# A change to a kernel

A Trainium2 kernel in raw Bass. Each change is traced through the code before it is run; then its result is given, and at the end why.

## The inputs

From the reference program:

~~~python
kernel_name = 'mk_gps_d4_gnn_r32_71f0c4'
~~~

The reference program's inputs, by name, type and shape:

~~~text
x: float32 [625, 512]
src: int32 [10000]
dst: int32 [10000]
edge_attr_8: float32 [10000, 8]
L0_gnn_Wl0: float32 [512, 512]
L0_gnn_bl0: float32 [512]
L0_gnn_Wr0: float32 [512, 512]
L0_gnn_g0: float32 [512]
L0_gnn_b0: float32 [512]
L0_gnn_Wl1: float32 [512, 512]
L0_gnn_bl1: float32 [512]
L0_gnn_Wr1: float32 [512, 512]
L0_gnn_g1: float32 [512]
L0_gnn_b1: float32 [512]
L0_gnn_Wl2: float32 [512, 512]
L0_gnn_bl2: float32 [512]
L0_gnn_Wr2: float32 [512, 512]
L0_gnn_g2: float32 [512]
L0_gnn_b2: float32 [512]
L0_gnn_a_prelu: float32 [1]
L0_mix_w_qkv: float32 [1536, 512]
L0_mix_w_out: float32 [512, 512]
L0_mix_b_out: float32 [512]
L0_ffn_Wr0: float32 [512, 4]
L0_ffn_W1_0: float32 [4, 512, 64]
L0_ffn_b1_0: float32 [4, 64]
L0_ffn_W2_0: float32 [4, 64, 512]
L0_ffn_b2_0: float32 [4, 512]
L0_ffn_Wr1: float32 [512, 8]
L0_ffn_W1_1: float32 [8, 512, 64]
L0_ffn_b1_1: float32 [8, 64]
L0_ffn_W2_1: float32 [8, 64, 512]
L0_ffn_b2_1: float32 [8, 512]
L1_gnn_W_self1: float32 [512, 512]
L1_gnn_W_neigh1: float32 [512, 512]
L1_gnn_b1: float32 [512]
L1_gnn_W_self2: float32 [512, 512]
L1_gnn_W_neigh2: float32 [512, 512]
L1_gnn_b2: float32 [512]
L1_mix_W_in: float32 [512, 512]
L1_mix_b_in: float32 [512]
L1_mix_Wq: float32 [64, 32]
L1_mix_Wk: float32 [64, 32]
L1_mix_Wv: float32 [64, 64]
L1_mix_W_out: float32 [512, 512]
L1_mix_b_out: float32 [512]
L1_ffn_W_f: float32 [1024, 512]
L1_ffn_b_f: float32 [512]
L1_ffn_W_i: float32 [1024, 512]
L1_ffn_b_i: float32 [512]
L1_ffn_W_c: float32 [1024, 512]
L1_ffn_b_c: float32 [512]
L1_ffn_W_o: float32 [1024, 512]
L1_ffn_b_o: float32 [512]
L2_gnn_Wq: float32 [512, 512]
L2_gnn_bq: float32 [512]
L2_gnn_Wk: float32 [512, 512]
L2_gnn_bk: float32 [512]
L2_gnn_Wv: float32 [512, 512]
L2_gnn_bv: float32 [512]
L2_gnn_Wo: float32 [512, 512]
L2_gnn_bo: float32 [512]
L2_mix_w_qkv: float32 [512, 1536]
L2_mix_w_proj: float32 [512, 512]
L2_mix_b_proj: float32 [512]
L2_ffn_gate_w: float32 [8, 512]
L2_ffn_w1: float32 [8, 512, 128]
L2_ffn_b1: float32 [8, 128]
L2_ffn_w2: float32 [8, 128, 512]
L2_ffn_b2: float32 [8, 512]
L2_ffn_sw1: float32 [512, 512]
L2_ffn_sb1: float32 [512]
L2_ffn_sw2: float32 [512, 512]
L2_ffn_sb2: float32 [512]
L3_gnn_W1: float32 [512, 256]
L3_gnn_b1: float32 [256]
L3_gnn_W2: float32 [256, 512]
L3_gnn_b2: float32 [512]
L3_gnn_Wg: float32 [512, 256]
L3_gnn_att_src: float32 [2, 128]
L3_gnn_att_dst: float32 [2, 128]
L3_gnn_bias_g: float32 [256]
L3_gnn_W3: float32 [256, 512]
L3_gnn_b3: float32 [512]
L3_mix_Wq: float32 [512, 512]
L3_mix_bq: float32 [512]
L3_mix_Wk: float32 [512, 512]
L3_mix_bk: float32 [512]
L3_mix_Wv: float32 [512, 512]
L3_mix_bv: float32 [512]
L3_mix_Wo: float32 [512, 512]
L3_mix_bo: float32 [512]
L3_mix_gamma: float32 [512]
L3_mix_beta: float32 [512]
L3_ffn_router_w: float32 [512, 8]
L3_ffn_router_b: float32 [8]
L3_ffn_Wi: float32 [8, 512, 2048]
L3_ffn_Wh: float32 [8, 512, 2048]
L3_ffn_b: float32 [8, 2048]
L3_ffn_Wo: float32 [8, 512, 512]
L3_ffn_bo: float32 [8, 512]
~~~

## The kernel

This version passes the check below. Parts that the changes do not touch are left out, as marked.

~~~python
from contextlib import ExitStack
import concourse.bass as bass
from concourse import mybir
F32 = mybir.dt.float32
BF16 = mybir.dt.bfloat16
F16 = mybir.dt.float16
I32 = mybir.dt.int32
U32 = mybir.dt.uint32
ALU = mybir.AluOpType
ACT = mybir.ActivationFunctionType
AX_X = mybir.AxisListType.X
LAST = 8
DONE = {1: "L0.done", 2: "F1.y", 3: "L1.done", 4: "L1f.hs", 5: "L2.done", 6: "L2f.eo1", 7: "L3.done", 8: "L3f.y7"}
N = 625
NT = 5
R = N // NT
D = 512
KC = D // 128
E = 10000
ET = 80
EP = E // ET
H = 8
# ... lines 23 to 28 stand in the diff
GX_FROM = (0, 40, 80, 120, 160, 202, 244, 286, 326, 366, 406, 448, 490, 532, 574, 616, N)
GX_STEPS = 42
GX_TILES = len(GX_FROM) - 1
GX_BASE = GX_FROM[:-2] + (N - GX_STEPS,)
GX_LEN = tuple(b - a for a, b in zip(GX_FROM[:-2], GX_FROM[1:-1])) + (GX_STEPS,)
GX_HOMES = 14
ROWS = {
    1: ["L0_gnn_bl0", "L0_gnn_g0", "L0_gnn_b0", "L0_gnn_bl1", "L0_gnn_g1", "L0_gnn_b1",
        "L0_gnn_bl2", "L0_gnn_g2", "L0_gnn_b2", "L0_mix_b_out"],
    2: ["L0_ffn_b1_0", "L0_ffn_b1_1"],
    3: ["L1_gnn_b1", "L1_gnn_b2", "L1_mix_b_out"],
    5: ["L2_gnn_bv", "L2_gnn_bo", "L2_mix_b_proj"],
    6: ["L2_ffn_sb2"],
    7: ["L3_gnn_b3", "L3_mix_bk", "L3_mix_bv", "L3_mix_bo", "L3_mix_gamma", "L3_mix_beta",
        "L3_gnn_bias_g", "L3_gnn_att_src", "L3_gnn_att_dst"],
    8: ["L3_ffn_router_b"],
}
ROW_HALVES = sorted(ROWS)
NROWS = max(len(x) for x in ROWS.values())
EBIAS = {2: ["L0_ffn_b2_0", "L0_ffn_b2_1"], 6: ["L2_ffn_b2"], 8: ["L3_ffn_bo"]}
COLS = [("L1_mix_b_in", 4),
        ("L2_ffn_b1", 8), ("L2_ffn_sb1", 4), ("L3_gnn_b1", 2), ("L3_gnn_b2", 4), ("L3_mix_bq", 4),
        ("L3_ffn_b", 128), ("L2_gnn_bq", 4), ("L2_gnn_bk", 4), ("a_prelu", 1)]
COL_AT, _n = {}, 0
for _name, _k in COLS:
    COL_AT[_name] = _n
    _n += _k
NCOLS = _n
WEIGHTS = [
    ("L0_gnn_Wl0", 4, 512, "L0.conv0"), ("L0_gnn_Wr0", 4, 512, "L0.conv0"),
    ("L0_wq", 4, 512, "L0.q"), ("L0_wk", 4, 512, "L0.k"), ("L0_wv", 4, 512, "L0.v"),
    ("L0_gnn_Wl1", 4, 512, "L0.conv1"), ("L0_gnn_Wr1", 4, 512, "L0.conv1"),
    ("L0_gnn_Wl2", 4, 512, "L0.conv2"), ("L0_gnn_Wr2", 4, 512, "L0.conv2"),
    ("L0_wo", 4, 512, "L0.out"),
    ("L0_ffn_W1_0", 4, 256, "F0.h"), ("L0_ffn_W2_0", 2, 512, "F0.y"),
    ("L0_ffn_W1_1", 4, 512, "F1.h"), ("L0_ffn_W2_1", 4, 512, "F1.y"),
# ... lines 65 to 68 left out
    ("L1_wx_i", 4, 512, "L1f.gx"), ("L1_wx_f", 4, 512, "L1f.gx"),
    ("L1_wx_o", 4, 512, "L1f.gx"), ("L1_wx_c", 4, 512, "L1f.gx"),
# ... lines 71 to 87 left out
TILES = [
# ... lines 89 to 103 left out
    ("L1f.xnT", 5, "A", 4), ("sort.ind", 1, "V", 4), ("sort.deg", 1, "V", 4), ("L1f.gx", 20, "V", 4), ("L1f.hs", 5, "V", 4),
# ... lines 105 to 121 left out
MADE = [
# ... lines 123 to 129 left out
    ("L0.xn", 5, 1), ("L0f.xn", 5, 2), ("L1.xn", 5, 3), ("L1f.xn", 5, 4), ("L2.xn", 5, 5), ("L2f.xn", 5, 6),
# ... lines 131 to 136 left out
    ("sort.srcdeg", 1, 4), ("L1f.scaled", 8, 4), ("L1f.halfbias", 1, 4),
    ("L1f.gxhi", 20, 4), ("L1f.gxrest", 20, 4), ("L1f.gxmid", 20, 4), ("L1f.gxlow", 20, 4), ("sort.offs", 2, 4), ("sort.place", 2, 4), ("sort.table", 1, 4),
# ... lines 139 to 150 left out
def network(nc, io, last):
    tiles = [t for t in TILES if t[3] <= last]
    first, evac_at, evacs = {}, {}, {"A": 0, "V": 0}
    g = 0
    for name, k, who, _ in tiles:
        first[name] = (g, k)
# ... lines 157 to 161 left out
    for name, k, half in MADE:
        if half <= last:
# ... lines 164 to 167 left out
    weights = [w for w in WEIGHTS if halves[w[3]] <= last]
    weight_at = {w[0]: n for n, w in enumerate(weights)}
    with ExitStack() as ctx:
        def sb(name, shape, dt=F32):
            return ctx.enter_context(nc.sbuf_tensor(name, shape, dt))
        def sem(name):
            return ctx.enter_context(nc.semaphore(name))
        PS = ctx.enter_context(nc.psum_tensor("PS", [128, SLOTS, 1024], F32))
        PSF = PS[:, :, :].rearrange("p s n -> p (s n)")
        ring = sb("ring", [128, RING, 2048])
        BUF = sb("BUF", [128, 10 * 2560])
        X = sb("X", [128, NT, D])
# ... lines 180 to 206 left out
        ls_pr = sb("ls_pr", [128, 2, 4])
        ls_c = sb("ls_c", [128, 2, 2])
        ls_th = sb("ls_th", [128, 2, 2])
        ls_turn = sb("ls_turn", [128, 2, 8, 32])
        pick = sb("pick", [128, N], BF16)
        picked = sb("picked", [128, 1], BF16)
        def B(n, count=1):
            return BUF[:, n * 2560:(n + count) * 2560]
        def rowsof(ap, w=D):
            return ap[0:R, 0:NT * w].rearrange("p (t f) -> p t f", t=NT)
        def colsof(ap, k=KC):
            return ap[:, 0:k * N].rearrange("p (c n) -> p c n", c=k)
        tile_full = sem("tile_full")
        evac = {"A": sem("evacuated_by_act"), "V": sem("evacuated_by_dve")}
        made_sem = {kind: sem(kind + "_ready") for kind in made_n}
        weight_in = [sem(f"weight_in{s}") for s in range(RING)]
        consts_in = sem("consts_in")
        blocks_in = sem("blocks_in")
        x_in = sem("x_in")
        edges_in = sem("edges_in")
        rows_in = sem("rows_in")
        ebias_in = sem("ebias_in")
        out_done = sem("out_done")
        dve_step = sem("dve_step")
        act_step = sem("act_step")
        pool_step = sem("pool_step")
        l1_hot = sem("l1_hot")
        l1_used = sem("l1_used")
        ls_full = [sem(f"ls_full{f}") for f in range(2)]
        ls_turned = [sem(f"ls_turned{f}") for f in range(2)]
        ls_turned_o = [sem(f"ls_turned_o{f}") for f in range(2)]
        ls_sig = [sem(f"ls_sig{f}") for f in range(2)]
        ls_out_gate = [sem(f"ls_out_gate{f}") for f in range(2)]
        ls_prod = [sem(f"ls_prod{f}") for f in range(2)]
        ls_cell = [sem(f"ls_cell{f}") for f in range(2)]
# ... lines 242 to 248 stand in the diff
        bias_in = sem("bias_in")
        gx_out = [sem(f"gx_out{u}") for u in range(2)]
        gx_first = sem("gx_first")
        gx_rest = sem("gx_rest")
        gx_late = sem("gx_late")
        ls_kept = sem("ls_kept")
        rk_keys = sem("rk_keys")
        rk_far = sem("rk_far")
        rk_hot = sem("rk_hot")
        rk_cum = sem("rk_cum")
        rk_pos = sem("rk_pos")
        rk_put = sem("rk_put")
        rk_all = sem("rk_all")
        attr_in = sem("attr_in")
        pad_out = sem("pad_out")
        scattered = [[sem(f"scattered{k}_{u}") for u in range(2)] for k in range(3)]
        sorted1_in = sem("sorted1_in")
        sorted_in = sem("sorted_in")
        dense_filled = sem("dense_filled")
        carry_out = sem("carry_out")
        carry_in = sem("carry_in")
        dense_in = [sem("dense_in0"), sem("dense_in1")]
        at_score = sem("at_score")
        at_biased = sem("at_biased")
        at_max = sem("at_max")
        at_exp = sem("at_exp")
        at_turned = sem("at_turned")
        at_copied = sem("at_copied")
        at_y = sem("at_y")
        sorted1_d = nc.dram_tensor("edges_by_dst", (E, 10), F32).ap()
        sorted_d = nc.dram_tensor("edges_by_cell", (E + 2, 10), F32).ap()
        dense_d = nc.dram_tensor("cell_bias", (N * N + E, H), F32).ap()
        carry_d = [nc.dram_tensor(f"carry{k}", (EP, 16), F32).ap() for k in range(2)]
        gx_d = nc.dram_tensor("gate_inputs", (N, 3, 4 * D), BF16).ap()
        state_d = [nc.dram_tensor(f"state{k}", (H, EP + 1), F32).ap() for k in range(2)]
        block = ctx.enter_context(nc.Block())
        def full(stage, i):
            return tile_full, first[stage][0] + i + 1
        def evacd(stage, i=None):
            g0, k = first[stage]
            who, n = evac_at[g0 + (k - 1 if i is None else i)]
            return evac[who], n
# ... lines 291 to 294 left out
        def slot(stage, i):
            return PS[:, (first[stage][0] + i) % SLOTS, :]
        def bank(stage, i):
            return slot(stage, i)[:, 0:512]
        def half_done(half):
            return evacd(DONE[half]) if DONE[half] in first else made(DONE[half])
# ... lines 301 to 308 left out
        def took(ins, stage, i):
            emitted[stage] = emitted.get(stage, 0) + 1
            assert emitted[stage] == i + 1
            ins.then_inc(evac[evac_at[first[stage][0] + i][0]], 1)
# ... lines 313 to 388 left out
        ls_sum = [[PS[:, 2 * u, 512 * f:512 * f + 256] for f in range(2)] for u in range(2)]
        gx_bias = BUF[:, 15360:15360 + 4 * D]
        gx_x = BUF[:, 17408:17408 + 4 * D].rearrange("p (u n) -> p u n", u=4)
        gx_parts = [BUF[:, 19456 + 3072 * u:22528 + 3072 * u].bitcast(BF16).rearrange("p (k n) -> p k n", k=3)
# ... lines 393 to 396 left out
        def gx_load(eng, g, signal):
            k = 3 * GX_LEN[g]
            eng.dma_start(BUF[:, gx_at[g % GX_HOMES]:gx_at[g % GX_HOMES] + 1024].bitcast(BF16)[0:k, :],
                          gx_d[GX_BASE[g]:GX_BASE[g] + GX_LEN[g], :, :].rearrange("t k c -> (t k) c")).then_inc(signal, 16)
        @block.sync
        def _(sp):
            with nc.allow_non_contiguous_dma("layouts"):
                sp.dma_start(src_i[0:EP, :, :], io["edges"]).then_inc(edges_in, 16)
                sp.dma_start(X[0:R, :, :], io["x"].rearrange("(t p) f -> p t f", p=R)).then_inc(x_in, 16)
                sp.dma_start(cols[:, :], io["cols"]).then_inc(consts_in, 16)
                sp.dma_start(wr[:, :, :, :], io["routers"]).then_inc(consts_in, 16)
                def sort_transfers():
                    sp.wait_ge(*made("sort.fill"))
                    for t in range(NT):
                        sp.dma_start(dense_d[t * R * N:(t + 1) * R * N, :].rearrange("c h -> (c h)").rearrange(
                                         "(r j w) -> r j w", r=R, j=10),
                                     far[0:R, :].unsqueeze(1).to_broadcast([R, 10, 500])).then_inc(dense_filled, 16)
                    for u in range(2):
                        sp.wait_ge(scattered[0][u], 8 * ET)
                    sp.dma_start(table[0:EP, :, :], sorted1_d.rearrange("(t p) c -> p t c", p=EP)).then_inc(sorted1_in, 16)
                    sp.wait_ge(pad_out, 32)
                    sp.wait_ge(rk_all, 2 * ET)
                    for u in range(2):
                        sp.wait_ge(scattered[1][u], 8 * ET)
                    sp.dma_start(sorted_e[0:EP, 1:ET + 1, :],
                                 sorted_d[1:E + 1, :].rearrange("(p t) c -> p t c", t=ET)).then_inc(sorted_in, 16)
                    sp.dma_start(sorted_e[0:EP, 0, :],
                                 sorted_d[0:E, :].rearrange("(p t) c -> p t c", t=ET)[:, 0, :]).then_inc(sorted_in, 16)
                    sp.dma_start(sorted_e[0:EP, ET + 1, :],
                                 sorted_d[2:E + 2, :].rearrange("(p t) c -> p t c", t=ET)[:, ET - 1, :]).then_inc(sorted_in, 16)
                    for k in range(2):
                        sp.wait_ge(*made("sort.car", k + 1))
                        sp.dma_start(carry_d[k], carry[k]).then_inc(carry_out, 16)
                        sp.wait_ge(carry_out, 32 * k + 16)
                        sp.dma_start(turned[k][0], carry_d[k][:, 0:H].rearrange("p h -> h p")).then_inc(carry_in, 16)
                        if k == 0:
                            sp.dma_start(turned[k][1], carry_d[k][:, H:H + 1].rearrange("p h -> h p").to_broadcast([H, EP])
                                         ).then_inc(carry_in, 16)
                        else:
                            sp.dma_start(turned[k][1], carry_d[k][:, H:2 * H].rearrange("p h -> h p")).then_inc(carry_in, 16)
                        sp.wait_ge(*made("sort.state", k + 1))
                        sp.dma_start(state_d[k], state[k]).then_inc(carry_out, 16)
                        sp.wait_ge(carry_out, 32 * k + 32)
                        sp.dma_start(came[k], state_d[k][:, 0:EP].rearrange("h p -> p h")).then_inc(carry_in, 16)
# ... lines 441 to 453 stand in the diff
                    if name == "L2_wq":
                        sp.wait_ge(*full("L1.out", NT - 1))
                        for q in range(4):
                            sp.dma_start(ls_w[:, q, :, :], io["L1_wh"][:, q, :, :]).then_inc(wh_in, 16)
                        gate_inputs()
                    if name == "L2_gnn_Wk":
                        sort_transfers()
                    if n >= RING:
                        old = weights[n - RING][3]
# ... lines 463 to 471 stand in the diff
            st.done(nc.gpsimd.memset(ident[:, :], 0.0))
            st.done(nc.gpsimd.memset(ones[:, :], 1.0))
            st.done(nc.gpsimd.memset(row_stage[0:1, :], -1.0))
            st.done(nc.gpsimd.memset(ctxd[:, :, :], 0.0))
            st.done(nc.gpsimd.memset(ksd[:, :, :], 0.0))
            st.done(nc.gpsimd.iota(iota[:, :], [[1, N]], base=0, channel_multiplier=0,
                                   allow_small_or_imprecise_dtypes=True))
            st.done(nc.gpsimd.iota(rev8[:, :], [[-1, 8]], base=8, channel_multiplier=0,
                                   allow_small_or_imprecise_dtypes=True))
            st.after()
            pool.dma_start(sorted_d[0:1, :], row_stage[0:1, :]).then_inc(pad_out, 16)
            pool.dma_start(sorted_d[E + 1:E + 2, :], row_stage[0:1, :]).then_inc(pad_out, 16)
            make(nc.gpsimd.affine_select(out=ident[:, :], in_=ident[:, :], compare_op=ALU.not_equal, fill=1.0,
                                         base=0, pattern=[[-1, 128]], channel_multiplier=1), "pre.consts")
            def mins(layer):
                tq, tk = colsof(tmpB), rowsof(tmpB)
                for c in range(KC):
                    pool.wait_ge(*evacd(layer + ".q", c))
                    make(nc.gpsimd.tensor_scalar(tq[:, c, :], qT[:, c, :], 0.0, None, ALU.min), layer + ".qmin")
                pool.wait_ge(*made(layer + ".qfm"))
                for t in range(NT):
                    pool.wait_ge(*evacd(layer + ".k", t))
                    make(nc.gpsimd.tensor_scalar(tk[:, t, :], kR[:, t, :], 0.0, None, ALU.min), layer + ".kmin")
            def load_rows(half):
                if half > 1:
                    pool.wait_ge(*half_done(half - 1))
                k = len(ROWS[half]) * D
                j = ROW_HALVES.index(half)
                pool.dma_start(rows[:, :, :].rearrange("p a b -> p (a b)")[:, 0:k],
                               io["rows"][j:j + 1, 0:k].to_broadcast([128, k])).then_inc(rows_in, 16)
                if half in EBIAS:
                    j = sorted(EBIAS).index(half)
                    pool.dma_start(eb[:, :, :], io["ebias"][j]).then_inc(ebias_in, 16)
            load_rows(1)
            rk = nc.gpsimd
            mins("L0")
            if last >= 2:
                load_rows(2)
            if last >= 3:
                st.done(nc.gpsimd.memset(duo[:, :], 0.0))
                st.after()
                with nc.allow_non_contiguous_dma("blocks"):
                    for h in range(2):
                        p = 64 * h
                        pool.dma_start(bdq[p:p + 64, 32 * h:32 * h + 32], io["L1_mix_Wq"]).then_inc(blocks_in, 16)
                        for c in range(2):
                            pool.dma_start(bdk[p:p + 64, c, 64 * c + 32 * h:64 * c + 32 * h + 32],
                                           io["L1_mix_Wk"]).then_inc(blocks_in, 16)
                        pool.dma_start(bdv[p:p + 64, p:p + 64], io["L1_mix_Wv"]).then_inc(blocks_in, 16)
                load_rows(3)
            if last >= 4:
                pool.wait_ge(*half_done(3))
                pool.dma_start(gx_bias, io["gx_bias"].to_broadcast([128, 4 * D])).then_inc(bias_in, 16)
                st.done(nc.gpsimd.memset(pick[:, :], 1.0))
                st.done(nc.gpsimd.memset(rest, 1.0))
                st.done(nc.gpsimd.memset(tri, 1.0))
                st.done(nc.gpsimd.memset(row0, 0.0))
                make(nc.gpsimd.memset(far, -BIG), "sort.fill")
                st.after()
                st.done(nc.gpsimd.memset(row0[0:1, :], 1.0))
                st.done(nc.gpsimd.affine_select(out=tri, in_=tri, compare_op=ALU.is_gt, fill=0.0, base=0,
                                                pattern=[[1, EP]], channel_multiplier=-1))
                st.done(nc.gpsimd.affine_select(out=rest, in_=rest, compare_op=ALU.is_gt, fill=0.0, base=1,
                                                pattern=[[-1, EP]], channel_multiplier=1))
                for g in range(GX_TILES):
                    a, b, s0 = GX_FROM[g], GX_FROM[g + 1], GX_FROM[g] - GX_BASE[g]
                    st.done(nc.gpsimd.affine_select(out=pick[:, a:b], in_=pick[:, a:b], compare_op=ALU.is_gt, fill=0.0,
                                                    base=1 - 3 * s0, pattern=[[-3, b - a]], channel_multiplier=1))
                st.after()
                for g in range(GX_TILES):
                    a, b, s0 = GX_FROM[g], GX_FROM[g + 1], GX_FROM[g] - GX_BASE[g]
                    ins = nc.gpsimd.affine_select(out=pick[:, a:b], in_=pick[:, a:b], compare_op=ALU.is_gt, fill=0.0,
                                                  base=3 + 3 * s0, pattern=[[3, b - a]], channel_multiplier=-1)
                    if g < GX_TILES - 1:
                        st.done(ins)
                    else:
                        make(ins, "sort.consts")
                pool.wait_ge(bias_in, 16)
                make(nc.gpsimd.tensor_scalar(gx_bias[:, 0:3 * D], gx_bias[:, 0:3 * D], 0.5, None, ALU.mult), "L1f.halfbias")
                pool.wait_ge(*evacd("L1f.gx"))
                pool.dma_start(attr[0:EP, :], io["attr"]).then_inc(attr_in, 16)
                def scatter_all(k, to, at, row):
                    for i in range(ET):
                        u = i % 2
                        pool.wait_ge(ls_turned[1], LS_SCATTER[k] + i + 1)
                        if i >= 2:
                            pool.wait_ge(scattered[k][u], 16 * (i // 2))
                        pool.indirect_dma_start(to, bass.IndirectOffsetOnAxis(ap=at[0:EP, i:i + 1], axis=0),
                                                row[0:EP, i, :], None).then_inc(scattered[k][u], 16)
# ... lines 561 to 568 stand in the diff
                pool.wait_ge(*made("sort.place", 1))
                pool.wait_ge(*made("sort.table"))
                scatter_all(0, sorted1_d, place, table)
                pool.wait_ge(*made("sort.place", 2))
                scatter_all(1, sorted_d, place, table)
                pool.wait_ge(dense_filled, 16 * NT)
                make(nc.gpsimd.iota(e_far, [[1, ET]], base=N * N, channel_multiplier=ET,
                                    allow_small_or_imprecise_dtypes=True), "sort.far")
                pool.wait_ge(*made("sort.cell"))
                scatter_all(2, dense_d, e_cell, e_bias)
            if last >= 5:
                load_rows(5)
                mins("L2")
                for t in range(NT):
                    if t == 0:
                        pool.wait_ge(*evacd("L2.num"))
                    elif t == 1:
                        pool.wait_ge(*full("L2.oT", NT - 1))
                    else:
                        pool.wait_ge(at_biased, H * (t - 1))
                    pool.dma_start(dense[t % 2].rearrange("p c h -> p (c h)"),
                                   dense_d[t * R * N:(t + 1) * R * N, :].rearrange("(r c) h -> r (c h)", r=R)
                                   ).then_inc(dense_in[t % 2], 16)
            if last >= 6:
                load_rows(6)
            if last >= 7:
                load_rows(7)
                pool.wait_ge(*made("L3.sd"))
                mins("L3")
            if last >= 8:
                load_rows(8)
        @block.tensor
        def _(pe):
            def begin(stage, i):
                g = first[stage][0] + i
                if g >= SLOTS:
                    who, n = evac_at[g - SLOTS]
# ... lines 606 to 748 left out
            if last >= 2:
# ... lines 750 to 757 left out
            if last >= 3:
# ... lines 759 to 810 left out
                                  for t in range(NT)])
                ins.then_inc(tile_full, 1)
                pe.wait_ge(*made("L1.kvd"))
                pe.wait_ge(*evacd("L1.kv"))
                pe.wait_ge(*evacd("L1.qT"))
                for t in range(NT):
                    o = begin("L1.num", t)
                    for g2 in range(2):
                        ins = nc.tensor.matmul(o[0:R, 256 * g2:256 * g2 + 256], mqT[:, g2, t * R:(t + 1) * R],
                                               kvd[:, g2, :], start=True, stop=True)
                    ins.then_inc(tile_full, 1)
                turn_rows("L1.oT", rowsof(B(8)), lambda t: pe.wait_ge(*evacd("L1.num", t)))
                pe.wait_ge(*evacd("L1.oT"))
                pe.wait_ge(*weight_ready("L1_mix_W_out"))
                dense_rows("L1.out", [(colsof(B(9)), weight("L1_mix_W_out"))])
            if last >= 4:
                turn_rows("L1f.xnT", xn, lambda t: pe.wait_ge(*made("L1f.xn", t + 1)))
                o = begin("sort.ind", 0)
                for a, b in ((0, 512), (512, N)):
                    ins = mm_all(o[0:R, a:b], [(ones[0:R, 0:R], AC[0:R, t, a:b]) for t in range(NT)])
                ins.then_inc(tile_full, 1)
                o = begin("sort.deg", 0)
                pe.wait_ge(*made("sort.srcdeg"))
                for t in range(NT):
                    ins = nc.tensor.matmul(o[0:R, 128 * t:128 * t + R], small[0:R, t:t + 1].to_broadcast([R, R]),
                                           ident[0:R, 0:R], start=True, stop=True)
                ins.then_inc(tile_full, 1)
                for gname in "oifc":
                    pe.wait_ge(*weight_ready("L1_wx_" + gname))
                for t in range(NT):
                    pe.wait_ge(*evacd("L1f.xnT", t))
                    for j, gname in enumerate("oifc"):
                        o = begin("L1f.gx", 4 * t + j)
                        mm_all(o[0:R, 0:D], [(lx[:, c, t * R:(t + 1) * R], weight("L1_wx_" + gname)[:, c, :])
                                             for c in range(KC)]).then_inc(tile_full, 1)
                pe.wait_ge(*evacd("L1f.gx"))
# ... lines 847 to 853 stand in the diff
                        for q in range(4):
                            nc.tensor.matmul(ls_sum[u][f][32 * q:32 * q + 1, :], picked[0:k, :],
                                             gx_tile[g][0:k, q, 2 * f:2 * f + 2, :, :].rearrange("p u j n -> p j u n"),
                                             start=True, stop=False, skip_group_check=True)
                    def add(f, c):
                        for q in range(4):
                            ins = nc.tensor.matmul(ls_sum[u][f][32 * q:32 * q + 1, :].rearrange("p (j n) -> p j n", j=4),
                                                   ls_hid[:, c:c + 1], ls_half[:, q, c, :, f, :],
                                                   start=False, stop=(c == KC - 1), skip_group_check=True)
                        return ins
                    pe.wait_ge(ls_picked, t + 1)
                    seed(0)
                    seed(1)
                    pe.wait_ge(ls_h[0], t * 2 + 1)
                    add(0, 0)
                    add(1, 0)
                    pe.wait_ge(ls_h[0], t * 2 + 2)
                    add(0, 1)
                    pe.wait_ge(ls_h[1], t * 2 + 1)
                    add(0, 2)
                    pe.wait_ge(ls_h[1], t * 2 + 2)
                    add(0, 3).then_inc(ls_full[0], 1)
                    add(1, 1).then_inc(ls_used, 1)
                    add(1, 2)
                    add(1, 3).then_inc(ls_full[1], 1)
                def stretches(a, b):
                    for g in range(GX_TILES):
                        lo, hi = max(a, GX_FROM[g]), min(b, GX_FROM[g + 1])
                        if lo < hi:
                            yield lo, hi, g
                def gx_ready(lo, g):
                    if lo == GX_FROM[g]:
                        if g == 0:
                            pe.wait_ge(gx_first, 3 * 16)
                        if g == 3:
                            pe.wait_ge(gx_rest, 16 * (GX_HOMES - 3))
# ... lines 890 to 932 left out
                for t in range(NT):
                    o = begin("L1f.hs", t)
# ... lines 935 to 938 left out
            if last >= 5:
# ... lines 940 to 1003 left out
            if last >= 6:
# ... lines 1005 to 1028 left out
            if last >= 7:
# ... lines 1030 to 1082 left out
            if last >= 8:
# ... lines 1084 to 1101 left out
        def _(act):
# ... lines 1103 to 1151 left out
            if last >= 2:
# ... lines 1153 to 1156 left out
                copy_rows("F0.y", lambda t: rowsof(B(4))[:, t, :])
                copy_turned("F1.xT", colsof(B(5)))
                exp_small("F1", 8)
                copy_probs("F1.pT", 8)
                copy_turned("F1.hT", colsof(B(3), 4), 4)
            if last >= 3:
                copy_turned("L1.xnT", xnT)
                copy_cols("L1.agg0", lambda c: agT[:, c, :], KC)
                act.wait_ge(consts_in, 2 * 16)
                cb = COL_AT["L1_mix_b_in"]
                copy_cols("L1.xm", lambda c: colsof(B(6))[:, c, :], KC, ACT.Identity,
                          bias=lambda c: cols[:, cb + c:cb + c + 1])
                mqR, mkT = rowsof(B(7), 256), colsof(B(8), 2)
                mkR = B(7)[0:R, 1280:2560].rearrange("p (t f) -> p t f", t=NT)
                for t in range(NT):
                    act.wait_ge(*evacd("L1.mq", t))
                    make(nc.scalar.activation(mqR[:, t, :], mqR[:, t, :], ACT.Exp), "L1.pexp")
                copy_cols("L1.mk", lambda c: mkT[:, c, :], 2)
                copy_rows("L1.mv", lambda t: rowsof(B(9))[:, t, :])
                act.wait_ge(*made("L1.kneg"))
                for c in range(2):
                    make(nc.scalar.activation(mkT[:, c, :], mkT[:, c, :], ACT.Exp, bias=small[:, 12 + c:13 + c],
                                              accum_out=small[:, 14 + c:15 + c]), "L1.kexps")
                copy_turned("L1.hT", hT)
                copy_cols("L1.agg1", lambda c: agT[:, c, :], KC)
                copy_turned("L1.qT", colsof(B(6), 2), 2)
                copy_rows("L1.kR", lambda t: mkR[:, t, :], 256)
                copy_rows("L1.num", lambda t: rowsof(B(8))[:, t, :])
                copy_turned("L1.oT", colsof(B(9)))
            if last >= 4:
                copy_turned("L1f.xnT", lx)
                def gx_mid(i):
                    t, j = i // 4, i % 4
                    act.wait_ge(*made("L1f.gxrest", i + 1))
                    make(nc.scalar.activation(gx_parts[t % 2][0:R, 1, D * j:D * j + D], gx_x[0:R, i % 4, :], ACT.Copy),
                         "L1f.gxmid")
# ... lines 1193 to 1199 stand in the diff
                    if i:
                        gx_mid(i - 1)
                    if i == 8:
                        act.wait_ge(wh_in, 64)
                    if 8 <= i < 16 and i % 2 == 0:
                        q = (i - 8) // 2
                        make(nc.scalar.activation(ls_w[:, q, :, 0:384], ls_w[:, q, :, 0:384], ACT.Copy, scale=0.25), "L1f.scaled")
                        make(nc.scalar.activation(ls_w[:, q, :, 384:512], ls_w[:, q, :, 384:512], ACT.Copy, scale=0.5), "L1f.scaled")
                gx_mid(4 * NT - 1)
                def gates(f, t):
                    act.wait_ge(ls_turned[f], t + 1)
                    nc.scalar.activation(ls_gate[:, f, 0:6], ls_turn[:, f, 2:8, 0], ACT.Tanh).then_inc(ls_sig[f], 1)
                    act.wait_ge(ls_turned_o[f], t + 1)
                    nc.scalar.activation(ls_gate[:, f, 8:10], ls_turn[:, f, 0:2, 0], ACT.Tanh).then_inc(ls_out_gate[f], 1)
                def cell(f, t):
                    act.wait_ge(ls_prod[f], t + 1)
                    for c in range(2):
                        nc.scalar.activation(ls_th[:, f, c:c + 1], ls_pr[:, f, c:c + 1], ACT.Tanh, scale=0.5,
                                             bias=ls_pr[:, f, 2 + c:3 + c]).then_inc(ls_tanh[f], 1)
                def keep(t):
                    act.wait_ge(ls_h[1], t * 2 + 4)
                    nc.scalar.activation(ls_out[:, :, bass.ds(t, 1)].rearrange("p c o -> p (c o)"), ls_hid[:, :],
                                         ACT.Copy).then_inc(ls_kept, 1)
                def pick_step(t):
                    act.wait_ge(ls_full[0], t)
                    nc.scalar.activation(picked[:, :], pick[:, bass.ds(t, 1)], ACT.Copy).then_inc(ls_picked, 1)
                def step(t, last=False):
                    if not last:
                        pick_step(t + 1)
                    gates(0, t)
                    cell(0, t)
                    gates(1, t)
                    cell(1, t)
                    keep(t)
                act.wait_ge(*made("sort.consts"))
                nc.scalar.activation(picked[:, :], pick[:, 0:1], ACT.Copy).then_inc(ls_picked, 1)
# ... lines 1236 to 1274 left out
            if last >= 5:
# ... lines 1276 to 1305 left out
            if last >= 6:
# ... lines 1307 to 1313 left out
            if last >= 7:
# ... lines 1315 to 1342 left out
            if last >= 8:
# ... lines 1344 to 1355 left out
        def _(dve):
# ... lines 1357 to 1389 left out
            Xr = X[0:R, :, :]
# ... lines 1391 to 1592 left out
            if last >= 2:
# ... lines 1594 to 1603 left out
            if last >= 3:
# ... lines 1605 to 1652 left out
            if last >= 4:
# ... lines 1654 to 1656 left out
                norm_x("L1f")
# ... lines 1658 to 1675 left out
                    st.after()
                    st.done(V.tensor_copy(offs_i, offs))
                    st.after()
                    st.done(V.tensor_scalar(offs_i, offs_i, 8, 8, ALU.logical_shift_right, ALU.logical_shift_left))
                    st.after()
                    st.done(V.tensor_copy(offs_hi[k], offs_i))
                    st.after()
                    make(V.tensor_tensor(offs_lo[k], offs, offs_hi[k], ALU.subtract), "sort.offs")
                    dve.wait_ge(*made("sort.offs", k + 1))
                def gx_rest_of(i):
                    t, j = i // 4, i % 4
                    dve.wait_ge(*made("L1f.gxhi", i + 1))
                    make(V.tensor_tensor(gx_x[0:R, i % 4, :], gx_x[0:R, i % 4, :], gx_parts[t % 2][0:R, 0, D * j:D * j + D],
                                         ALU.subtract), "L1f.gxrest")
                def gx_low(i):
                    t, j = i // 4, i % 4
                    dve.wait_ge(*made("L1f.gxmid", i + 1))
                    make(V.tensor_tensor(gx_parts[t % 2][0:R, 2, D * j:D * j + D], gx_x[0:R, i % 4, :],
                                         gx_parts[t % 2][0:R, 1, D * j:D * j + D], ALU.subtract), "L1f.gxlow")
                dve.wait_ge(*made("L1f.halfbias"))
                for i in range(4 * NT):
                    t, j = i // 4, i % 4
                    dve.wait_ge(*full("L1f.gx", i))
                    if i >= 4:
                        dve.wait_ge(*made("L1f.gxlow", i - 3))
                    o, b = bank("L1f.gx", i)[0:R, :], gx_bias[0:R, D * j:D * j + D]
                    if j < 3:
                        ins = V.scalar_tensor_tensor(gx_x[0:R, i % 4, :], o, 0.5, b, ALU.mult, ALU.add)
                    else:
                        ins = V.tensor_tensor(gx_x[0:R, i % 4, :], o, b, ALU.add)
                    took(ins, "L1f.gx", i)
                    if i == 5:
                        offsets(0, cnt_dst)
                    if i == 9:
                        offsets(1, cnt)
                    if i >= 1:
                        gx_rest_of(i - 1)
                    if i >= 2:
                        gx_low(i - 2)
                gx_rest_of(4 * NT - 1)
                gx_low(4 * NT - 2)
                gx_low(4 * NT - 1)
                def rank_place(i, u):
                    dve.wait_ge(rk_hot, i + 1)
                    dve.wait_ge(rk_cum, i + 1)
                    V.tensor_tensor_reduce(out=junk, in0=hot_rank[u], in1=PS[0:EP, 1, 0:N], scale=1.0, scalar=0.0,
                                           op0=ALU.mult, op1=ALU.add, accum_out=small[0:EP, 42 + u:43 + u]).then_inc(rk_pos, 1)
                def rank_put(i, u):
                    dve.wait_ge(rk_pos, i + 1)
                    V.tensor_copy(place_f[0:EP, bass.ds(i, 1)], small[0:EP, 42 + u:43 + u]).then_inc(rk_put, 1)
                def turn(f, t, u):
                    dve.wait_ge(ls_full[f], t + 1)
                    V.transpose(ls_turn[:, f, 2:8, :], ls_sum[u][f][:, 64:256].rearrange("p (g n) -> p g n", g=6)
                                ).then_inc(ls_turned[f], 1)
                def turn_o(f, t, u):
                    dve.wait_ge(ls_full[f], t + 1)
                    V.transpose(ls_turn[:, f, 0:2, :], ls_sum[u][f][:, 0:64].rearrange("p (g n) -> p g n", g=2)
                                ).then_inc(ls_turned_o[f], 1)
                def product(f, t):
                    dve.wait_ge(ls_sig[f], t + 1)
                    dve.wait_ge(ls_state[f], t + 1)
                    V.scalar_tensor_tensor(ls_pr[:, f, :], ls_gate[:, f, 0:4], 1.0, ls_gate[:, f, 4:8],
                                           ALU.add, ALU.mult).then_inc(ls_prod[f], 1)
                def cell(f, t):
                    dve.wait_ge(ls_prod[f], t + 1)
                    V.scalar_tensor_tensor(ls_c[:, f, :], ls_pr[:, f, 0:2], 0.5, ls_pr[:, f, 2:4],
                                           ALU.mult, ALU.add).then_inc(ls_cell[f], 1)
                def halve(f, t):
                    dve.wait_ge(ls_cell[f], t + 1)
                    V.tensor_scalar(ls_gate[:, f, 6:8], ls_c[:, f, :], 0.5, None, ALU.mult).then_inc(ls_state[f], 1)
                def hidden(f, c, t):
                    if c == 0:
                        dve.wait_ge(ls_out_gate[f], t + 1)
                    if (f, c) == (0, 0):
                        dve.wait_ge(ls_kept, t + 1)
                        dve.wait_ge(ls_used, t + 1)
                    dve.wait_ge(ls_tanh[f], t * 2 + (c + 1))
                    V.scalar_tensor_tensor(ls_hid[:, 2 * f + c:2 * f + c + 1], ls_gate[:, f, 8 + c:9 + c], 1.0,
                                           ls_th[:, f, c:c + 1], ALU.add, ALU.mult).then_inc(ls_h[f], 1)
                def step(t, u, between=None):
                    turn(0, t, u)
                    turn_o(0, t, u)
                    product(0, t)
                    cell(0, t)
                    hidden(0, 0, t)
                    turn(1, t, u)
                    hidden(0, 1, t)
                    turn_o(1, t, u)
                    halve(0, t)
                    product(1, t)
                    cell(1, t)
                    if between:
                        between()
# ... lines 1769 to 1777 stand in the diff
                            step(it * 4 + (t0 + 2 * u), 0)
                            rank_place(it * 2 + (ET * k + u), u)
                            step(it * 4 + (t0 + 2 * u + 1), 1, lambda: rank_put(it * 2 + (ET * k + u), u))
                def steps(a, b):
                    with dve.Fori(0, (b - a) // 2) as it:
                        for u in range(2):
                            step(it * 2 + (a + u), u)
                    if (b - a) % 2:
                        step(b - 1, 0)
                def shared(ap):
                    return ap.unsqueeze(1).to_broadcast([EP, H, ap.shape[1]])
                def spread_out(ap):
                    return ap.unsqueeze(2).to_broadcast([EP, H, ET])
                V.tensor_copy(keys[0:EP, 0:ET], ids[0:EP, 1, :]).then_inc(rk_keys, 1)
                rank_pass(0, 0)
                dve.wait_ge(rk_put, ET)
                dve.wait_ge(attr_in, 16)
                make(V.tensor_copy(place[0:EP, :], place_f[0:EP, 0:ET]), "sort.place")
                st.done(V.tensor_copy(table[0:EP, :, 0:2], ids[0:EP, :, :].rearrange("p j t -> p t j")))
                st.after()
                make(V.tensor_copy(table[0:EP, :, 2:10], attr[0:EP, :].rearrange("p (t c) -> p t c", c=8)), "sort.table")
                steps(2 * ET, LS_B)
                dve.wait_ge(sorted1_in, 16)
                V.tensor_copy(keys[0:EP, ET:2 * ET], table[0:EP, :, 0]).then_inc(rk_keys, 1)
                rank_pass(1, LS_B)
                dve.wait_ge(rk_put, 2 * ET)
                make(V.tensor_scalar(place[0:EP, :], place_f[0:EP, ET:2 * ET], 1.0, None, ALU.add), "sort.place")
                steps(LS_B + 2 * ET, LS_Q[0])
                dve.wait_ge(sorted_in, 48)
                st.done(V.scalar_tensor_tensor(e_key, sorted_e[0:EP, :, 0], float(N), sorted_e[0:EP, :, 1], ALU.mult, ALU.add))
                st.done(V.tensor_copy(by_head(eb_h), sorted_e[0:EP, 1:ET + 1, 2:10].rearrange("p t h -> p h t")))
                st.done(V.memset(e_zero, 0.0))
                st.after()
                st.done(V.tensor_tensor(e_same, e_key[:, 1:ET + 2], e_key[:, 0:ET + 1], ALU.is_equal))
                st.after()
                st.done(V.tensor_scalar(e_pen, e_same, 1.0, BIG, ALU.subtract, ALU.mult))
# ... lines 1814 to 1872 left out
                for t in range(NT):
                    dve.wait_ge(*full("L1f.hs", t))
                    took(V.scalar_tensor_tensor(Xr[:, t, :], bank("L1f.hs", t)[0:R, :], 0.5, Xr[:, t, :],
                                                ALU.mult, ALU.add), "L1f.hs", t)
                    dve.wait_ge(*evacd("L1f.hs", t))
                    measure(Xr, t)
            if last >= 5:
# ... lines 1880 to 1915 left out
            if last >= 6:
# ... lines 1917 to 1945 left out
            if last >= 7:
# ... lines 1947 to 2040 left out
            if last >= 8:
# ... lines 2042 to 2072 left out
        for name, k in [m[:2] for m in MADE if m[2] <= last] + [t[:2] for t in tiles]:
            assert emitted.get(name, 0) == k, name
def kernel(**inputs):
# ... lines 2076 to 2146 left out
    io, fed = {}, {}
    for name, v in arrays.items():
        v = np.ascontiguousarray(v)
        fed["in_" + name] = v
        io[name] = nc.dram_tensor("in_" + name, v.shape, mybir.dt.from_np(v.dtype), kind="ExternalInput").ap()
    io["out"] = nc.dram_tensor("result", (N, D), F32, kind="ExternalOutput").ap()
    network(nc, io, LAST)
    r = run(nc, [fed], core_ids=[0])
    return r.results[0]["result"]
~~~

## The check

Each version is built for the chip and then run in the instruction-level simulator with its race detector on. The run must end, and the outputs must be finite and agree with the reference within bounds. A version can fail by a data race, a semaphore race, a deadlock, NaN or inf, wrong values, a read of memory that it has not written, or a refusal by the build. The simulator fills memory that was never written with NaN and refuses most reads of bytes that still belong to an earlier tile.

## Change 1, to the kernel above

~~~diff
--- before.py
+++ after.py
@@ -23,6 +23,7 @@
 BIG = 1.0e30
 RING = 4
 SLOTS = 4
+ROW_SPLIT = ((0, 112), (112, R))
 LS_B = 250
 LS_Q = (498, 508, 518, 528, 538)
 LS_SCATTER = (2 * ET, LS_B + 2 * ET, LS_Q[4])
@@ -242,7 +243,6 @@
         ls_tanh = [sem(f"ls_tanh{f}") for f in range(2)]
         wh_in = sem("wh_in")
         ls_h = [sem(f"ls_h{f}") for f in range(2)]
-        ls_blank = sem("ls_blank")
         ls_used = sem("ls_used")
         ls_picked = sem("ls_picked")
         ls_state = [sem(f"ls_state{f}") for f in range(2)]
@@ -441,13 +441,15 @@
                 def gate_inputs():
                     for t in range(NT):
                         sp.wait_ge(*made("L1f.gxlow", 4 * t + 4))
-                        sp.dma_start(gx_d[t * R:(t + 1) * R, :, :], gx_parts[t % 2][0:R, :, :]).then_inc(gx_out[t % 2], 16)
+                        for a, b in ROW_SPLIT:
+                            sp.dma_start(gx_d[t * R + a:t * R + b, :, :], gx_parts[t % 2][a:b, :, :]
+                                         ).then_inc(gx_out[t % 2], 16)
                         if t == 0:
-                            sp.wait_ge(gx_out[0], 16)
+                            sp.wait_ge(gx_out[0], 32)
                             for g in range(3):
                                 gx_load(sp, g, gx_first)
-                    sp.wait_ge(gx_out[0], 48)
-                    sp.wait_ge(gx_out[1], 32)
+                    sp.wait_ge(gx_out[0], 96)
+                    sp.wait_ge(gx_out[1], 64)
                     for g in range(3, GX_HOMES):
                         gx_load(sp, g, gx_rest)
                 for n, (name, k, w, user) in enumerate(weights):
@@ -463,9 +465,11 @@
                         sp.wait_ge(*full(old, first[old][1] - 1))
                     sp.dma_start(ring[:, n % RING, 0:k * w].rearrange("p (k w) -> p k w", k=k),
                                  io[name]).then_inc(weight_in[n % RING], 16)
-            sp.wait_ge(*half_done(last))
-            sp.dma_start(io["out"].rearrange("(t p) f -> p t f", p=R), X[0:R, :, :]).then_inc(out_done, 16)
-            sp.wait_ge(out_done, 16)
+            for t in range(NT):
+                sp.wait_ge(*evacd("L3f.y7", t))
+                for a, b in ROW_SPLIT:
+                    sp.dma_start(io["out"][t * R + a:t * R + b, :], X[a:b, t, :]).then_inc(out_done, 16)
+            sp.wait_ge(out_done, 32 * NT)
         @block.gpsimd
         def _(pool):
             st = Steps(pool, pool_step)
@@ -561,8 +565,8 @@
                     for u in range(2):
                         pool.wait_ge(scattered[k][u], 8 * ET)
                 pool.wait_ge(pad_out, 32)
-                pool.wait_ge(gx_out[0], 48)
-                pool.wait_ge(gx_out[1], 32)
+                pool.wait_ge(gx_out[0], 96)
+                pool.wait_ge(gx_out[1], 64)
                 pool.wait_ge(ls_turned[1], GX_FROM[2] + 2)
                 for g in range(GX_HOMES, GX_TILES):
                     gx_load(pool, g, gx_late)
@@ -847,7 +851,6 @@
                 pe.wait_ge(*made("L1f.scaled"))
                 pe.wait_ge(*made("sort.offs", 1))
                 pe.wait_ge(*made("sort.consts"))
-                pe.wait_ge(ls_blank, 4)
                 def step(t, u, g):
                     def seed(f):
                         k = 3 * GX_LEN[g]
@@ -1193,7 +1196,7 @@
                 for i in range(4 * NT):
                     t, j = i // 4, i % 4
                     if t >= 2 and j == 0:
-                        act.wait_ge(gx_out[t % 2], 16 * (t // 2))
+                        act.wait_ge(gx_out[t % 2], 32 * (t // 2))
                     act.wait_ge(*evacd("L1f.gx", i))
                     make(nc.scalar.activation(gx_parts[t % 2][0:R, 0, D * j:D * j + D], gx_x[0:R, i % 4, :], ACT.Copy),
                          "L1f.gxhi")
@@ -1769,9 +1772,6 @@
                     hidden(1, 0, t)
                     hidden(1, 1, t)
                     halve(1, t)
-                for u in range(2):
-                    for f in range(2):
-                        V.memset(ls_sum[u][f], 0.0).then_inc(ls_blank, 1)
                 def rank_pass(k, t0):
                     with dve.Fori(0, ET // 2) as it:
                         for u in range(2):
~~~

### Trace

1. Hunks in order.
   - `ROW_SPLIT = ((0, 112), (112, R))` is a new constant, with R = 625 // 5 = 125.
   - The semaphore `ls_blank` is no longer allocated.
   - `gate_inputs` stores each t in two DMAs from `gx_parts[t % 2]`. Its waits on `gx_out` become 32, 96 and 64.
   - The final output goes from one DMA of `X` to ten, each pair behind `evacd("L3f.y7", t)`. The end wait is `32 * NT`.
   - The pool waits on `gx_out` become 96 and 64.
   - The tensor engine loses `pe.wait_ge(ls_blank, 4)`.
   - The scalar engine waits for `32 * (t // 2)` instead of `16 * (t // 2)`.
   - The vector engine loses four memsets of `ls_sum[u][f]`, in slots 0 and 2 of `PS`, columns 0:256 of both banks.

2. `ROW_SPLIT` geometry. The pieces are 0:112 (112 rows) and 112:125 (13 rows), which together cover 125 rows with no overlap. In DRAM, `gx_d[t * R + a:t * R + b]` gives rows 0..111 and 112..124 for t=0, rows 250..361 and 362..374 for t=2, and up to row 624 for t=4. Source and destination shapes are [112, 3, 2048] and [13, 3, 2048], both BF16. A DMA may start at partition 112, and dim 0 carries the partitions. Legal.

3. `gx_out` counts. u=0 is used by t=0, 2, 4, giving 3·32 = 96. u=1 is used by t=1, 3, giving 64. The sync and pool waits use exactly 96 and 64, so they are reached only when every piece has landed.

4. Can the partial wait of 32 be met by the wrong increments? At t=2, j=0 the scalar engine waits for `gx_out[0]` ≥ 32. The t=2 stores are issued only after `made("L1f.gxlow", 12)`, and that needs `gxhi` of t=2, which follows this wait. So only t=0's two DMAs can have contributed, and 32 is their full sum. The Trainium skill's DMA page warns that two DMAs in flight on one semaphore make intermediate counts meaningless; here only the full sum of the pair is awaited. At t=3 the wait is 32 on `gx_out[1]`, with only t=1's pair issued. At t=4 it is 64 on `gx_out[0]`, from t=0 and t=2. The sync wait of 32 after t=0 is met by the same pair. The buffers are protected as well: `gxmid` and `gxlow` of t=2 follow its `gxhi`.

5. `gx_first` loads. Tile g covers GX_FROM rows 0..40, 40..80 and 80..120, all inside t=0 (0..124). They are read after both pieces landed, since the 32 wait comes first.

6. Output. `evacd("L3f.y7", t)` yields the semaphore and count of tile t's evacuation, and `DONE[8]` names the same stage. The old wait, `half_done(8)`, was the last tile's count. Ten DMAs of 16 give 160 = 32·5. A possible hazard is that `X[:, t, :]` is written again after its `took`; the lines of that stage (2042 to 2072) are left out. The L1f analogue writes `Xr[:, t, :]` in the `took` instruction itself, and the stage name as last-done marker fits that. No printed line shows a later write.

7. Removal of `ls_blank`: ordering first. The wait held the tensor engine until the vector engine had blanked the banks. What now orders `seed` after old readers of slots 0 and 2? `pe.wait_ge(*evacd("L1f.gx"))` covers twenty tiles, i.e. five uses of each of four slots, all taken by the vector engine, so the earlier contents are consumed. `turn` waits on `ls_full[f]`. No other wait names `ls_blank` in the printed lines, so there is no deadlock or dangling name.

8. Accumulation without the memset. `seed` has `start=True`, which clears the bits of the bank in the quadrant and overwrites. For q = 0..3 it writes partition 32q, columns 0:256 of its bank. Later `add` matmuls use `start=False` on the same columns and accumulate. So partitions 0, 32, 64 and 96 are right without any zeroing.

9. Who reads the rest? `V.transpose(ls_turn[:, f, 2:8, :], ls_sum[u][f][:, 64:256]...)` takes all 128 partitions, and `turn_o` takes columns 0:64 of all 128. The matmuls write only four of those partitions. The other 124 were given 0.0 by the removed memset. Question: does any earlier write leave them defined?

10. Bank 0 (f=0): `L1f.gx` writes `o[0:R, 0:D]`, so partitions 0..124 of columns 0:512 in every slot hold gate data. Partitions 125..127 depend on earlier column-layout stages such as `L1f.xnT` or the `L1.agg` tiles, whose columns on 128 partitions would cover 0:256. Probably defined, with several such tiles over four slots.

11. Bank 1 (f=1): `ls_sum[u][1]` is columns 512:768 of slots 0 and 2. Printed writers that reach past 512 are `sort.ind` with `(512, N)`, i.e. columns 512..624 on 125 partitions, and `sort.deg` with `128 * t + R`, ending at 637 on 125 partitions. Column-layout stages end at N = 625. Row stages use `bank`, 512 wide. `L1.num` stops at 512. So columns 637..767 have no printed writer outside partitions 32q. The rank results sit in slot 1 (`PS[0:EP, 1, 0:N]`), also ending at 625. Other stages are left out, but their writes together would have to cover the rest of columns 512..767 on all 128 partitions in both slots.

12. First trip: t=0, u=0. After `ls_full[1]` reaches 1, `turn(1, 0, 0)` reads columns 576:768 of slot 0 on partitions 0..127. At columns 640..767, partition 125 for instance has never been written, so it holds the simulator's NaN. u=1 does the same in slot 2 at t=1.

13. Does the NaN matter to values? The transpose works on 32×32 blocks, so column 0 of each output block comes from row 32q. `gates` reads only `ls_turn[:, f, 2:8, 0]` and `ls_turn[:, f, 0:2, 0]`. So the NaN stays in unused columns and the result would be numerically right. The check, however, also fails a read of memory not written, and the transpose does read it.

14. Weighing. The DMA splitting, the counts and the ordering close. The removed memsets were the only printed writer of most of the bank 1 area that `turn` reads. The forecast is a failure at the first `turn(1, ...)`, as a read of never-written PSUM. Reporting of the same event as NaN on the way comes second. A pass remains possible if an unseen stage filled the columns or if the unused NaN is tolerated.

Verdict before the run: it reads memory that it has not written, or goes out of bounds (chance of passing: 20 in 100).

### Result

The version read memory that it had not written, or went out of bounds.

~~~text
RuntimeError: Attempt to read data for psum tensor PS (id: 1) accessed memory that's partially uninitialized
~~~

## Trying a fix

Steps 11 and 12 found it: the message names `PS` as partially uninitialized but gives no address, so the first failing transpose is not identified. The fault is the removed `V.memset(ls_sum[u][f], 0.0)`; its `ls_blank` handshake must return too, ordering the fills before `seed`.

~~~diff
--- before.py
+++ after.py
@@ -244,4 +244,5 @@
         wh_in = sem("wh_in")
         ls_h = [sem(f"ls_h{f}") for f in range(2)]
+        ls_blank = sem("ls_blank")
         ls_used = sem("ls_used")
         ls_picked = sem("ls_picked")
@@ -852,4 +853,5 @@
                 pe.wait_ge(*made("sort.offs", 1))
                 pe.wait_ge(*made("sort.consts"))
+                pe.wait_ge(ls_blank, 4)
                 def step(t, u, g):
                     def seed(f):
@@ -1773,4 +1775,7 @@
                     hidden(1, 1, t)
                     halve(1, t)
+                for u in range(2):
+                    for f in range(2):
+                        V.memset(ls_sum[u][f], 0.0).then_inc(ls_blank, 1)
                 def rank_pass(k, t0):
                     with dve.Fori(0, ET // 2) as it:
~~~

Four memsets again fill all 128 partitions of both halves in slots 0 and 2, and the wait for 4 puts them before the matmuls, so each transpose reads written words. The row split stays in place, with its counts of 32, 64, 96 and 160. The remaining risk is a fault that the early stop hid, chiefly a write to `X` in a left-out line after a tile's `L3f.y7` count. The new counts look consistent, so a pass is likely. Chance of passing: 90 in 100.

The patched version passed the check.

The run confirms that with the four memsets and the wait back, the check passes; it was not run on a chip. It also passes the row split with its counts. The patch cures the fault and gives up one part of the change, the removal of `ls_blank` and its fills. It does not show that all four fills are needed: "both halves" means columns 0:256 of each bank, and slot 0 or 2 of bank 0 may have had other writers.

## Why change 1 failed

The rule that decides the case, that never-written PSUM must as a rule not be read, is the checker's, shown by the message. It covers what an instruction reads, whether or not the value is used later. Before the change, `V.memset(ls_sum[u][f], 0.0)` gave every byte of `ls_sum` a value, and `pe.wait_ge(ls_blank, 4)` held the matmuls behind the fills.

By the code a chip would likely be unharmed (not run): the transpose works in 32×32 blocks, and `gates` reads only index 0 of each block, which comes from partitions 32q. Stale lanes end in columns that no printed line reads.

The trace in hindsight. Steps 9, 11 and 12 decided it. The result settles part of the doubt of steps 11, 13 and 14: unused lanes are not tolerated, and part of what the transposes read had no other writer. That this part lies in bank 1, which step 12 says flatly, is likely but not shown. Step 10 on partitions 125 to 127 of bank 0 rested on unseen tiles and stays open, since the message names no bank. Step 6 rested on left-out lines; the patched version keeps the split output and passes, which settles it for the simulator.

To carry over. When a change drops a memset, list the partitions and columns that the later reader covers, not only the ones whose values are used, and find another writer for each. Matmuls with a one-row output leave the rest of a 32-row transpose block unwritten.
